# A change to a kernel

A Trainium2 kernel in raw Bass. Each change is traced through the code before it is run; then its result is given, and at the end why.

## The inputs

From the reference program:

~~~python
kernel_name = 'mk_xattn_seq_d2_seqx_r4_d86a6b'
~~~

The reference program's inputs, by name, type and shape:

~~~text
x: float32 [16, 512, 256]
ctx_1024: float32 [16, 64, 256]
itok_BxS_0_255: int32 [16, 512]
L0_xattn_gamma_q: float32 [256]
L0_xattn_gamma_kv: float32 [256]
L0_xattn_Wq: float32 [256, 256]
L0_xattn_Wk: float32 [256, 256]
L0_xattn_Wv: float32 [256, 256]
L0_xattn_Wo: float32 [256, 256]
L1_xattn_Wq: float32 [256, 256]
L1_xattn_bq: float32 [256]
L1_xattn_Wk: float32 [256, 256]
L1_xattn_bk: float32 [256]
L1_xattn_Wv: float32 [256, 256]
L1_xattn_bv: float32 [256]
L1_xattn_Wf: float32 [256, 256]
L1_xattn_bf: float32 [256]
L1_xattn_ln_gamma: float32 [256]
L1_xattn_ln_beta: float32 [256]
~~~

## The kernel

This version passes the check below. Parts that the changes do not touch are left out, as marked.

~~~python
import concourse.bass as bass
from concourse import mybir
from contextlib import ExitStack
B, T, D, K, H = 16, 512, 256, 64, 16
HD = D // H
P = 128
DC = D // P
TT = T // P
PAIRS = H // 2
HPH = H // DC
EPS_RMS = 1.1920929e-07
EPS_DEN = 1e-06
LN_EPS = 1e-05
CT = B * K // P
RING = 4
C_ID, C_HEAD, C_HALF, C_DEN, C_POS, C_END = 0, 128, 136, 138, 234, 236
def xattn_pair(nc: bass.Bass, xT, ctx, ctxT, idx, gq, gkv, wq0T, wk0T, wv0T, wo0T,
               wq1, bq1, wk1, bk1, wv1, bv1, wf1, bf1, ln_g, ln_b, consts, out):
    f32 = mybir.dt.float32
    f32r = mybir.dt.float32r
    i32 = mybir.dt.int32
    ALU = mybir.AluOpType
    ACT = mybir.ActivationFunctionType
    AX = mybir.AxisListType
    es = ExitStack()
    with es:
        def sb(name, shape, dt=f32):
            return es.enter_context(nc.sbuf_tensor(name, shape, dt))
        def sem(name):
            return es.enter_context(nc.semaphore(name))
        cst = sb("cst", [P, C_END])
        ident = cst[:, C_ID:C_ID + P]
        head_mask = cst[:, C_HEAD:C_HEAD + HPH]
        half_mask = cst[:, C_HALF:C_HALF + 2]
        den_sel = cst[:, C_DEN:C_DEN + 96].rearrange("p (s c) -> p s c", s=3)
# ... lines 36 to 44 left out
        x_ring = sb("x_ring", [P, RING, DC, T])
# ... lines 46 to 49 left out
        w_hi = {n: sb("wh_" + n, [P, DC, D], f32r) for n in ("q0", "o0", "q1")}
        w_lo = {n: sb("wl_" + n, [P, DC, D], f32r) for n in ("q0", "o0", "q1")}
        k0_hi = sb("k0_hi", [P, DC, B * K], f32r)
        k0_lo = sb("k0_lo", [P, DC, B * K], f32r)
        kb_hi = sb("kb_hi", [P, DC, HPH * K], f32r)
        kb_lo = sb("kb_lo", [P, DC, HPH * K], f32r)
# ... lines 56 to 60 left out
        x_hi = sb("x_hi", [P, DC, T], f32r)
        x_lo = sb("x_lo", [P, DC, T], f32r)
        q0_hi = sb("q0_hi", [P, DC, T], f32r)
        q0_lo = sb("q0_lo", [P, DC, T], f32r)
        w = sb("w", [P, PAIRS, T])
        den_sb = sb("den_sb", [P, T])
# ... lines 67 to 69 left out
        o_hi = sb("o_hi", [P, DC, T], f32r)
        o_lo = sb("o_lo", [P, DC, T], f32r)
        xp_hi = sb("xp_hi", [P, DC, T], f32r)
        xp_lo = sb("xp_lo", [P, DC, T], f32r)
# ... lines 74 to 88 left out
        xsq, rep_sb, oT, _, xpT, q1T, _, _ = (bufs[:, n, :].rearrange("p (c t) -> p c t", c=DC) for n in range(8))
# ... lines 90 to 102 left out
        ps = es.enter_context(nc.psum_tensor("ps", [P, 8, 512], f32))
# ... lines 104 to 111 left out
        above_ready, mask_ready, xsq_ready, xh_ready, xl_ready = map(sem, (
            "above_ready", "mask_ready", "xsq_ready", "xh_ready", "xl_ready"))
        q0_mm, q0h_ready, q0l_ready, s_mm, relu_done, w_ready = map(sem, (
            "q0_mm", "q0h_ready", "q0l_ready", "s_mm", "relu_done", "w_ready"))
        den_mm, num_mm, den_cp, denT_mm, dmin_ready, dcl_ready, rden_ready = map(sem, (
            "den_mm", "num_mm", "den_cp", "denT_mm", "dmin_ready", "dcl_ready", "rden_ready"))
        rexp_ready, rep_mm, rep_cp, o_ready, oh_ready, ol_ready = map(sem, (
            "rexp_ready", "rep_mm", "rep_cp", "o_ready", "oh_ready", "ol_ready"))
        xp_mm, xp_ready, xph_ready, xpl_ready, q1_mm, q1_ready, sc_mm = map(sem, (
            "xp_mm", "xp_ready", "xph_ready", "xpl_ready", "q1_mm", "q1_ready", "sc_mm"))
        smax_ready, sdiff_ready, ex_ready, ssum_ready, rsum_ready, enf_ready, enh_ready, en_ready = map(sem, (
            "smax_ready", "sdiff_ready", "ex_ready", "ssum_ready", "rsum_ready", "enf_ready", "enh_ready", "en_ready"))
        eT_mm, eT_ready, z_mm = map(sem, ("eT_mm", "eT_ready", "z_mm"))
# ... lines 125 to 128 left out
        FIRST_STEADY, LAST_STEADY = 2, B - 1
        def steps(engine, step):
            step(0, None, None)
            step(1, 0, None)
            with engine.Fori(FIRST_STEADY, LAST_STEADY) as i:
                step(i, i - 1, i - 2)
            step(B - 1, B - 2, B - 3, last=True)
            step(None, B - 1, B - 2)
            step(None, None, B - 1)
        def first(n):
            return isinstance(n, int) and n == 0
        def f32_view(t):
            return t.bitcast(f32)
        RESULTS = ["act"] * 4 + ["act"] * 4 + ["dve"] * 4 + ["act"] * CT + ["dve"] * CT
        K1, V1, K0, V0, VF = 0, 4, 8, 12, 12 + CT
        def copied_until(n, engine):
            return sum(e == engine for e in RESULTS[:n + 1])
        @block.sync
        def _(sp):
            def weight(name, src, done):
                sp.dma_start(raw[name], src.rearrange("(c p) e -> p c e", p=P)).then_inc(done, 16)
            def load(i):
                sp.dma_start(x_ring[:, i % RING, :, :], xT[i].rearrange("(c p) t -> p c t", p=P)).then_inc(x_in, 16)
                sp.dma_start(idx_ring[:, i % RING, :], idx[i].partition_broadcast(P)).then_inc(idx_in, 16)
            for i, v in enumerate((gq, gkv, bq1, bk1, bv1)):
                sp.dma_start(vec[:, i, :], v).then_inc(consts_in, 16)
            sp.dma_start(cst[:, :], consts).then_inc(consts_in, 16)
            weight("k1", wk1, wk1_in)
            sp.dma_start(ctxT_sb, ctxT.rearrange("(c p) n -> p c n", p=P)).then_inc(ctxT_in, 16)
            sp.dma_start(ctx_sb, ctx.rearrange("(t p) d -> p t d", p=P)).then_inc(ctx_in, 16)
            weight("v1", wv1, wv1_in)
            weight("k0", wk0T, w0_in)
# ... lines 161 to 166 left out
            for t, v in ((bf_row, bf1), (lng_row, ln_g), (lnb_row, ln_b)):
                sp.dma_start(t[:, :], v.partition_broadcast(P)).then_inc(w1_in, 16)
            sp.wait_ge(prep_act, copied_until(VF - 1, "act"))
            for half in range(2):
                for odd in range(2):
                    sp.dma_start(v0d[half * K:(half + 1) * K, odd::2, :], v0n[odd * K:(odd + 1) * K, :, :]).then_inc(v0d_in, 16)
            sp.wait_ge(x_in, 16)
            sp.wait_ge(idx_in, 16)
            load(1)
            sp.wait_ge(prep_dve, copied_until(VF + CT - 1, "dve"))
            sp.wait_ge(weights_ready, 3)
            for half in range(2):
                for odd in range(2):
                    sp.dma_start(vfd[half * K:(half + 1) * K, odd::2, :], vfn[odd * K:(odd + 1) * K, :, :]).then_inc(vfd_in, 16)
            for i in range(2, RING):
                sp.wait_ge(x_in, 16 * i)
                sp.wait_ge(idx_in, 16 * i)
                load(i)
            with sp.Fori(1, B - RING + 1) as read:
                sp.wait_ge(mask_ready, read)
                sp.wait_ge(xp_ready, read)
                sp.wait_ge(x_in, 16 * read + 16 * (RING - 1))
                sp.wait_ge(idx_in, 16 * read + 16 * (RING - 1))
                load(read + (RING - 1))
        @block.gpsimd
        def _(pool):
            G = nc.gpsimd
# ... lines 194 to 196 left out
            G.memset(k1T[:, :, B * K:], 0.0).then_inc(k1_padded, 1)
            pool.wait_ge(cms_done, CT)
            G.tensor_scalar(cmean[:, :], cms[:, :], 1.0 / D, EPS_RMS, ALU.mult, ALU.add).then_inc(cmean_done, 1)
            pool.wait_ge(cmean_done, 1)
            pool.wait_ge(half_set, 3)
            G.tensor_tensor(crs[:, :], cmean[:, :], minus_half[:, :], ALU.pow).then_inc(crs_done, 1)
            def build_kblk(f):
                for table, blk in ((k0_hi, kb_hi), (k0_lo, kb_lo)):
                    for g in range(DC):
                        i = G.tensor_tensor(blk[:, g, :].rearrange("p (h k) -> p h k", k=K),
                                            f32_view(table[:, g, bass.ts(f, K)]).unsqueeze(1).broadcast_to([P, HPH, K]),
                                            head_mask.unsqueeze(2).broadcast_to([P, HPH, K]), ALU.mult)
                i.then_inc(kblk_ready, 1)
            def build_vblk(f):
                G.tensor_tensor(vblk[:, :, :].rearrange("p c (j d) -> p c j d", j=2),
                                v0d[:, f, :].rearrange("p (c j d) -> p c j d", j=2, d=HD),
                                half_mask.unsqueeze(1).unsqueeze(3).broadcast_to([P, PAIRS, 2, HD]),
                                ALU.mult).then_inc(vblk_ready, 1)
            def split_x_lo(f):
                pool.wait_ge(xh_ready, f + 1)
                G.tensor_tensor(x_lo[:, :, :], x_ring[:, f % RING, :, :], f32_view(x_hi[:, :, :]), ALU.subtract).then_inc(xl_ready, 1)
            pool.wait_ge(consts_in, 16 * 6)
            split_x_lo(0)
            pool.wait_ge(prep_dve, copied_until(V0 - 1, "dve"))
            build_kblk(0)
            pool.wait_ge(v0d_in, 16 * 4)
            build_vblk(0)
            def step(f, b, n, last=False):
                if n is not None:
                    pool.wait_ge(var_ready, n + 1)
                    G.tensor_tensor(veps[:, :], var[:, :], ln_eps[:, :], ALU.add).then_inc(veps_ready, 1)
                    pool.wait_ge(veps_ready, n + 1)
                    G.tensor_tensor(rstd[:, :], veps[:, :], minus_half[:, 0:TT], ALU.pow).then_inc(rstd_ready, 1)
                    pool.wait_ge(rstd_ready, n + 1)
                    pool.wait_ge(nmean_ready, n + 1)
                    G.tensor_tensor(nbias[:, :], nmean[:, :], rstd[:, :], ALU.mult).then_inc(nbias_ready, 1)
                if f is not None and not last:
                    split_x_lo(f + 1)
                if n is not None:
                    pool.wait_ge(zn_ready, n + 1)
                    if not first(n):
                        pool.wait_ge(out_done, 16 * n)
                    G.tensor_tensor(zo, zn, lng_row[:, :].unsqueeze(1).broadcast_to([P, TT, D]), ALU.mult).then_inc(zg_ready, 1)
                    pool.wait_ge(zg_ready, n + 1)
                    G.tensor_tensor(zo, zo, lnb_row[:, :].unsqueeze(1).broadcast_to([P, TT, D]), ALU.add).then_inc(zo_ready, 1)
                    pool.wait_ge(zo_ready, n + 1)
                    pool.dma_start(out[n].rearrange("(j p) d -> p j d", p=P), zo).then_inc(out_done, 16)
                if f is not None and not last:
                    pool.wait_ge(s_mm, 4 * f + 4)
                    build_kblk(f + 1)
                    pool.wait_ge(num_mm, f + 1)
                    build_vblk(f + 1)
                if f is not None:
                    if b is not None:
                        pool.wait_ge(z_mm, b + 1)
                    else:
                        pool.wait_ge(vfd_in, 16 * 4)
                    G.tensor_tensor(vf_hi[:, :], vfd[:, f, :], zeros[:, :], ALU.add).then_inc(vfh_ready, 1)
            steps(pool, step)
            pool.wait_ge(out_done, 16 * B)
        @block.tensor
        def _(pe):
            mm = nc.tensor.matmul
            def result(n, parts):
                if n >= 4:
                    owner = RESULTS[n - 4]
                    pe.wait_ge(prep_act if owner == "act" else prep_dve, copied_until(n - 4, owner))
                for i, (stationary, moving, cols) in enumerate(parts):
                    last = mm(ps[:, 4 + n % 4, 0:cols], stationary, moving, start=(i == 0), stop=(i == len(parts) - 1))
                last.then_inc(prep_mm, 1)
            def transposed(n0, name, src):
                for e in range(DC):
                    for n in range(2):
                        result(n0 + 2 * e + n, [(raw[name][:, c, e * P:(e + 1) * P], src[:, c, n * 512:(n + 1) * 512], 512)
                                                for c in range(DC)])
# ... lines 272 to 277 left out
            for t in range(CT):
# ... lines 279 to 281 left out
                for c in range(DC):
                    last = nc.tensor.transpose(ps[:, t % 4, c * P:(c + 1) * P], kn[:, t, c * P:(c + 1) * P], ident)
                last.then_inc(knT_mm, 1)
            pe.wait_ge(knT_cp, CT)
            pe.wait_ge(folded, 3)
# ... lines 287 to 289 left out
            pe.wait_ge(w1_in, 16 * 6)
            pe.wait_ge(prep_act, copied_until(K0 - 1, "act"))
            for t in range(CT):
                result(VF + t, [(v1T[:, c, t * P:(t + 1) * P], raw["f1"][:, c, :], D) for c in range(DC)])
            pe.wait_ge(prep_dve, copied_until(VF + CT - 1, "dve"))
            pe.wait_ge(weights_ready, 3)
            pe.wait_ge(k1_padded, 1)
            def split_product(o, hi, lo, m_hi, m_lo, chunks):
                for n, c in enumerate(chunks):
                    mm(o, hi(c), m_hi(c), start=(n == 0), stop=False)
                    mm(o, hi(c), m_lo(c), start=False, stop=False)
                    last = mm(o, lo(c), m_hi(c), start=False, stop=(n == len(chunks) - 1))
                return last
            def project(bank0, name, m_hi, m_lo, done):
                for e in range(DC):
                    last = split_product(ps[:, bank0 + e, :],
                                         lambda c: w_hi[name][:, c, e * P:(e + 1) * P],
                                         lambda c: w_lo[name][:, c, e * P:(e + 1) * P],
                                         lambda c: m_hi[:, c, :], lambda c: m_lo[:, c, :], range(DC))
                last.then_inc(done, 1)
            def scores(f, b, pairs):
                for c in pairs:
                    if c == 2 and b is not None:
                        pe.wait_ge(xp_ready, b + 1)
                    if c >= 4 and c % 2 == 0:
                        pe.wait_ge(relu_done, 4 * f + (c - 4) // 2 + 1)
                    cols = slice((c % 4) * P, (c % 4 + 1) * P)
                    last = split_product(ps[:, c % 4, :], lambda g: kb_hi[:, g, cols], lambda g: kb_lo[:, g, cols],
                                         lambda g: q0_hi[:, g, :], lambda g: q0_lo[:, g, :], [c // 4])
                    if c % 2:
                        last.then_inc(s_mm, 1)
            def step(f, b, n, last=False):
                if f is not None:
                    pe.wait_ge(xh_ready, f + 1)
                    pe.wait_ge(xl_ready, f + 1)
                    project(0, "q0", x_hi, x_lo, q0_mm)
                if b is not None:
                    pe.wait_ge(oh_ready, 2 * b + 2)
                    pe.wait_ge(ol_ready, 2 * b + 2)
                    project(2, "o0", o_hi, o_lo, xp_mm)
                if f is not None:
                    pe.wait_ge(q0h_ready, f + 1)
                    pe.wait_ge(q0l_ready, f + 1)
                    pe.wait_ge(kblk_ready, f + 1)
                    scores(f, b, range(0, 4))
                    scores(f, b, range(4, PAIRS))
                if b is not None:
                    pe.wait_ge(xph_ready, b + 1)
                    pe.wait_ge(xpl_ready, b + 1)
                    if not first(b):
                        pe.wait_ge(zn_ready, b)
                    project(6, "q1", xp_hi, xp_lo, q1_mm)
                def numerators(g):
                    for q in range(4):
                        i = mm(ps[32 * q:32 * q + 32, 4 + g, :], vblk[:, 4 * g + q, :], w[:, 4 * g + q, :],
                               start=True, stop=True)
                    return i
                def denominators(g):
                    for q in range(4):
                        i = mm(ps[32 * q:32 * q + 32, 6, :], den_sel[:, g, :], w[:, 4 * g + q, :],
                               start=(g == 0), stop=(g == DC - 1 and q > 0))
                    return i
                if f is not None:
                    pe.wait_ge(vblk_ready, f + 1)
                    if b is not None:
                        pe.wait_ge(o_ready, 2 * b + 2)
                    pe.wait_ge(w_ready, 4 * f + 2)
                    numerators(0)
                if b is not None:
                    pe.wait_ge(q1_ready, b + 1)
                if f is not None:
                    denominators(0)
                if b is not None:
                    for j in range(TT):
                        for c in range(DC):
                            i = mm(ps[:, 7, j * P:(j + 1) * P], q1T[:, c, j * P:(j + 1) * P],
                                   k1T[:, c, bass.ds(b * K, 2 * K)], start=(c == 0), stop=(c == DC - 1))
                    i.then_inc(sc_mm, 1)
                if f is not None:
                    pe.wait_ge(w_ready, 4 * f + 4)
                    denominators(1)
                    pe.wait_ge(xsq_ready, f + 1)
                    for c in range(DC):
                        i = mm(ps[0:32, 6, :], den_sel[:, 2, :], xsq[:, c, :], start=False, stop=(c == DC - 1))
                    i.then_inc(den_mm, 1)
                    numerators(1).then_inc(num_mm, 1)
                    pe.wait_ge(den_cp, f + 1)
                    for j in range(TT):
                        i = nc.tensor.transpose(ps[:, 6, j * P:(j + 1) * P], den_sb[:, j * P:(j + 1) * P], ident)
                    i.then_inc(denT_mm, 1)
                if b is not None:
                    pe.wait_ge(en_ready, b + 1)
                    for j in range(TT):
                        i = nc.tensor.transpose(ps[:, 7, j * P:(j + 1) * P],
                                                f32_view(en[:, j, :, :]).rearrange("p a k -> p (a k)"), ident)
                    i.then_inc(eT_mm, 1)
                    if f is not None:
                        pe.wait_ge(dcl_ready, f + 1)
                    for j in range(TT):
                        if j == 2:
                            pe.wait_ge(eT_ready, b + 1)
                        for c in range(DC):
                            at = (j % 2) * D + c * P
                            mm(ps[:, 6 + j // 2, at:at + P], xpT[:, c, j * P:(j + 1) * P], ident,
                               is_transpose=True, start=(at == 0), stop=False, skip_group_check=True)
                if f is not None:
                    pe.wait_ge(rexp_ready, f + 1)
                    for g in range(DC):
                        for j in range(TT):
                            i = nc.tensor.transpose(ps[:, 2 + g, j * P:(j + 1) * P], rexp[:, j, g * P:(g + 1) * P], ident)
                        i.then_inc(rep_mm, 1)
                if b is not None:
# ... lines 402 to 410 left out
        def _(act):
            A = nc.scalar.activation
            act.wait_ge(consts_in, 16 * 6)
            act.wait_ge(ctx_in, 16)
            for t in range(CT):
                if t:
                    act.wait_ge(cms_done, t)
                A(csq, ctx_sb[:, t, :], ACT.Square, accum_out=cms[:, t:t + 1]).then_inc(cms_done, 1)
            def copy_out(n, dst, cols, func, **kw):
                act.wait_ge(prep_mm, n + 1)
                return A(dst, ps[:, 4 + n % 4, 0:cols], func, **kw)
            for n0, dst, bias in ((K1, k1T, 3), (V1, v1T, 4)):
# ... lines 423 to 426 left out
            for t in range(CT):
                act.wait_ge(knT_mm, t + 1)
                A(knT[:, :, t * P:(t + 1) * P], ps[:, t % 4, 0:D].rearrange("p (c n) -> p c n", c=DC), ACT.Copy).then_inc(knT_cp, 1)
            for e in range(DC):
                for h in range(2):
                    copy_out(K0 + 2 * e + h, k0_hi[:, e, h * 512:(h + 1) * 512], 512, ACT.Copy).then_inc(k0h_cp, 1)
            for t in range(CT):
                copy_out(V0 + t, v0n[:, t, :], D, ACT.Copy).then_inc(prep_act, 1)
            def split_x_hi(f):
                act.wait_ge(x_in, 16 * f + 16)
                if not first(f):
                    act.wait_ge(q0_mm, f)
                A(x_hi[:, :, :], x_ring[:, f % RING, :, :], ACT.Copy).then_inc(xh_ready, 1)
            def square(f, k):
                act.wait_ge(relu_done, 4 * f + k + 1)
                A(w[:, 2 * k:2 * k + 2, :], w[:, 2 * k:2 * k + 2, :], ACT.Square).then_inc(w_ready, 1)
            split_x_hi(0)
            def step(f, b, n, last=False):
                if f is not None:
                    act.wait_ge(q0_mm, f + 1)
                    A(q0_hi[:, :, :], ps[:, 0:2, :], ACT.Copy).then_inc(q0h_ready, 1)
                    if not last:
                        split_x_hi(f + 1)
                    if not first(f):
                        act.wait_ge(den_mm, f)
                    A(xsq, x_ring[:, f % RING, :, :], ACT.Square).then_inc(xsq_ready, 1)
                if n is not None:
                    act.wait_ge(z_mm, n + 1)
                    act.wait_ge(nbias_ready, n + 1)
                    if not first(n):
                        act.wait_ge(zg_ready, n)
                    for j in range(TT):
                        i = A(zn[:, j, :], ps[:, 6 + j // 2, (j % 2) * D:(j % 2 + 1) * D], ACT.Identity,
                              bias=nbias[:, j:j + 1], scale=rstd[:, j:j + 1])
                    i.then_inc(zn_ready, 1)
                if b is not None:
                    act.wait_ge(xp_ready, b + 1)
                    A(xp_hi[:, :, :], xpT, ACT.Copy).then_inc(xph_ready, 1)
                if f is not None:
                    for k in range(4):
                        square(f, k)
                if b is not None:
                    act.wait_ge(q1_mm, b + 1)
                    for e in range(DC):
                        i = A(q1T[:, e, :], ps[:, 6 + e, :], ACT.Gelu, bias=vec[:, 2, e:e + 1])
                    i.then_inc(q1_ready, 1)
                    act.wait_ge(sdiff_ready, b + 1)
                    A(ex[:, :, :], sdiff[:, :, :], ACT.Exp).then_inc(ex_ready, 1)
                if f is not None:
                    act.wait_ge(den_mm, f + 1)
                    A(den_sb[:, :], ps[:, 6, :], ACT.Copy).then_inc(den_cp, 1)
                if b is not None:
                    act.wait_ge(eT_mm, b + 1)
                    A(eT[:, :], ps[:, 7, :], ACT.Copy).then_inc(eT_ready, 1)
                if f is not None:
                    for g in range(DC):
                        act.wait_ge(rep_mm, 2 * f + g + 1)
                        A(rep_sb[:, g, :], ps[:, 2 + g, :], ACT.Copy).then_inc(rep_cp, 1)
                    for g in range(DC):
                        act.wait_ge(o_ready, 2 * f + g + 1)
                        A(o_hi[:, g, :], oT[:, g, :], ACT.Copy).then_inc(oh_ready, 1)
            steps(act, step)
        @block.vector
        def _(dve):
            V = nc.vector
            dve.wait_ge(consts_in, 16 * 6)
            dve.wait_ge(w0_in, 16 * 3)
            for n, g in (("k0", 1), ("v0", 1), ("q0", 0)):
                for c in range(DC):
                    last = V.tensor_scalar(raw[n][:, c, :], raw[n][:, c, :], vec[:, g, c:c + 1], None, ALU.mult)
                last.then_inc(folded, 1)
            dve.wait_ge(crs_done, 1)
            for t in range(CT):
# ... lines 500 to 502 left out
            for i, n in enumerate(("q0", "o0", "q1")):
                V.tensor_copy(w_hi[n][:, :, :], raw[n]).then_inc(weights_hi, 1)
                dve.wait_ge(weights_hi, i + 1)
                V.tensor_tensor(w_lo[n][:, :, :], raw[n], f32_view(w_hi[n][:, :, :]), ALU.subtract).then_inc(weights_ready, 1)
            for e in range(DC):
                for h in range(2):
                    dve.wait_ge(k0h_cp, 2 * e + h + 1)
                    V.tensor_tensor(k0_lo[:, e, h * 512:(h + 1) * 512], ps[:, 4 + (K0 + 2 * e + h) % 4, :],
                                    f32_view(k0_hi[:, e, h * 512:(h + 1) * 512]), ALU.subtract).then_inc(prep_dve, 1)
            for t in range(CT):
                dve.wait_ge(prep_mm, VF + t + 1)
                V.tensor_tensor(vfn[:, t, :], ps[:, 4 + (VF + t) % 4, 0:D], bf_row[:, :], ALU.add).then_inc(prep_dve, 1)
            def build_mask(f):
                dve.wait_ge(idx_in, 16 * f + 16)
                V.tensor_scalar(above[:, :], idx_ring[:, f % RING, :], pos, -1.0, ALU.subtract, ALU.is_ge).then_inc(above_ready, 1)
                dve.wait_ge(above_ready, f + 1)
                V.scalar_tensor_tensor(mask[:, :], idx_ring[:, f % RING, :], pos1, above[:, :], ALU.is_le, ALU.mult).then_inc(mask_ready, 1)
            build_mask(0)
            def relu_mask(f, k):
                dve.wait_ge(s_mm, 4 * f + k + 1)
                V.scalar_tensor_tensor(w[:, 2 * k:2 * k + 2, :], ps[:, 2 * (k % 2):2 * (k % 2) + 2, :], 0.0,
                                       mask[:, :].unsqueeze(1).broadcast_to([P, 2, T]), ALU.max, ALU.mult).then_inc(relu_done, 1)
            def step(f, b, n, last=False):
                if f is not None:
                    dve.wait_ge(q0h_ready, f + 1)
                    V.tensor_tensor(q0_lo[:, :, :], ps[:, 0:2, :], f32_view(q0_hi[:, :, :]), ALU.subtract).then_inc(q0l_ready, 1)
                if b is not None:
                    dve.wait_ge(xp_mm, b + 1)
                    V.tensor_tensor(xpT, ps[:, 2:4, :], x_ring[:, b % RING, :, :], ALU.add).then_inc(xp_ready, 1)
                if f is not None:
                    dve.wait_ge(mask_ready, f + 1)
                    if not first(f):
                        dve.wait_ge(num_mm, f)
                    relu_mask(f, 0)
                    relu_mask(f, 1)
                if b is not None:
                    dve.wait_ge(vfh_ready, b + 1)
                    V.tensor_tensor(vf_lo[:, :], vfd[:, b, :], f32_view(vf_hi[:, :]), ALU.subtract).then_inc(vf_ready, 1)
                    dve.wait_ge(xph_ready, b + 1)
                    V.tensor_tensor(xp_lo[:, :, :], xpT, f32_view(xp_hi[:, :, :]), ALU.subtract).then_inc(xpl_ready, 1)
                if f is not None:
                    relu_mask(f, 2)
                    relu_mask(f, 3)
                    if not last:
                        build_mask(f + 1)
                if b is not None:
                    dve.wait_ge(sc_mm, b + 1)
                    sc = ps[:, 7, :].rearrange("p (j n) -> p j n", n=P)[:, :, 0:K]
                    def per_row(t):
                        return t[:, :].unsqueeze(2).broadcast_to([P, TT, K])
                    V.tensor_reduce(smax[:, :], sc, AX.X, ALU.max).then_inc(smax_ready, 1)
                    dve.wait_ge(smax_ready, b + 1)
                    V.tensor_tensor(sdiff[:, :, :], sc, per_row(smax), ALU.subtract).then_inc(sdiff_ready, 1)
                    dve.wait_ge(ex_ready, b + 1)
                    V.tensor_reduce(ssum[:, :], ex[:, :, :], AX.X, ALU.add).then_inc(ssum_ready, 1)
                    dve.wait_ge(ssum_ready, b + 1)
                    V.reciprocal(rsum[:, :], ssum[:, :]).then_inc(rsum_ready, 1)
                    dve.wait_ge(rsum_ready, b + 1)
                    V.tensor_tensor(enf[:, :, :], ex[:, :, :], per_row(rsum), ALU.mult).then_inc(enf_ready, 1)
                    dve.wait_ge(enf_ready, b + 1)
                    V.tensor_copy(en[:, :, 0, :], enf[:, :, :]).then_inc(enh_ready, 1)
                    dve.wait_ge(enh_ready, b + 1)
                    V.tensor_tensor(en[:, :, 1, :], enf[:, :, :], f32_view(en[:, :, 0, :]), ALU.subtract).then_inc(en_ready, 1)
                if f is not None:
                    dve.wait_ge(denT_mm, f + 1)
                    dT = ps[:, 6, :].rearrange("p (j q r) -> p j q r", j=TT, q=4)
                    V.tensor_scalar(dmin[:, :], dT[:, :, 0, 4], 16.0 * EPS_DEN / D, 16.0 * EPS_DEN * EPS_RMS,
                                    ALU.mult, ALU.add).then_inc(dmin_ready, 1)
                    dve.wait_ge(dmin_ready, f + 1)
                    for g in range(DC):
                        i = V.tensor_tensor(dcl[:, :, HPH * g:HPH * (g + 1)].rearrange("p j (q i) -> p j q i", i=2),
                                            dT[:, :, :, 2 * g:2 * g + 2],
                                            dmin[:, :].unsqueeze(2).unsqueeze(3).broadcast_to([P, TT, 4, 2]), ALU.max)
                    i.then_inc(dcl_ready, 1)
                    dve.wait_ge(dcl_ready, f + 1)
                    V.reciprocal(rden[:, :, :], dcl[:, :, :]).then_inc(rden_ready, 1)
                    dve.wait_ge(rden_ready, f + 1)
# ... lines 580 to 585 left out
                    for g in range(DC):
                        dve.wait_ge(oh_ready, 2 * f + g + 1)
                        V.tensor_tensor(o_lo[:, g, :], oT[:, g, :], f32_view(o_hi[:, g, :]), ALU.subtract).then_inc(ol_ready, 1)
                if b is not None:
                    dve.wait_ge(z_mm, b + 1)
# ... lines 591 to 595 left out
                    V.tensor_tensor(mean_gap[:, :], mean_e, mean_o, ALU.subtract)
                    V.scalar_tensor_tensor(nmean2[:, :], mean_e, -1.0, mean_o, ALU.mult, ALU.subtract)
                    V.tensor_tensor(m2_sum[:, :], m2_e, m2_o, ALU.add).then_inc(parts_ready, 1)
                    dve.wait_ge(parts_ready, b + 1)
                    V.scalar_tensor_tensor(gap_sq[:, :], mean_gap[:, :], 0.25, mean_gap[:, :], ALU.mult, ALU.mult).then_inc(gap_ready, 1)
                    V.tensor_scalar(nmean[:, :], nmean2[:, :], 0.5, None, ALU.mult).then_inc(nmean_ready, 1)
                    dve.wait_ge(gap_ready, b + 1)
                    V.scalar_tensor_tensor(var[:, :], m2_sum[:, :], 1.0 / D, gap_sq[:, :], ALU.mult, ALU.add).then_inc(var_ready, 1)
            steps(dve, step)
def shape_constants():
    import numpy as np
    c = np.zeros((P, C_END), np.float32)
    r = np.arange(P)
    c[r, C_ID + r] = 1.0
    c[r, C_HEAD + r // HD] = 1.0
    c[r, C_HALF + r // K] = 1.0
    for s in range(2):
        c[r, C_DEN + 32 * s + 2 * s + r // K] = 1.0
    c[:, C_DEN + 64 + 4] = 1.0
    c[:, C_POS] = r % K
    c[:, C_POS + 1] = r % K + 1
    return c
def kernel(**inputs):
# ... lines 619 to 622 left out
    def by_partition(v):
        return np.ascontiguousarray(v.reshape(DC, P).T)
# ... lines 625 to 638 left out
    args = [nc.dram_tensor(k, v.shape, mybir.dt.from_np(v.dtype), kind="ExternalInput").ap() for k, v in arrays.items()]
    args.append(nc.dram_tensor("out", (B, T, D), mybir.dt.float32, kind="ExternalOutput").ap())
# ... lines 641 to 644 left out
~~~

## The check

Each version is built for the chip and then run in the instruction-level simulator with its race detector on. The run must end, and the outputs must be finite and agree with the reference within bounds. A version can fail by a data race, a semaphore race, a deadlock, NaN or inf, wrong values, a read of memory that it has not written, or a refusal by the build. The simulator fills memory that was never written with NaN and refuses most reads of bytes that still belong to an earlier tile. The race detector takes semaphore waits and drains, with what follows from them, as order. Queue order serves between TensorE's matmuls and transposes, except in the row-tile case below; on another engine it does not order a compute instruction's write after an earlier compute instruction's read, whatever the distance. It also counts as data races, when nothing orders them, two engines on one PSUM bank and 32-partition quadrant, reads included; two matmuls from different row tiles of one tiling mode into one bank and quadrant; and two Pool instructions in which different Q7 cores both read or both write the same 16 partitions, the cores being counted from each operand's start partition. A wait on an engine's compute instruction covers its earlier compute instructions. Most reads of SBUF or PSUM bytes last written under another tensor's name are refused, padding included.

## Change 1, to the kernel above

~~~diff
--- before.py
+++ after.py
@@ -135,6 +135,18 @@
             step(B - 1, B - 2, B - 3, last=True)
             step(None, B - 1, B - 2)
             step(None, None, B - 1)
+        def steps_turned(engine, head, tail):
+            head(0, None)
+            tail(0, None)
+            head(1, 0)
+            tail(1, 0)
+            head(FIRST_STEADY, FIRST_STEADY - 1)
+            with engine.Fori(FIRST_STEADY, LAST_STEADY) as i:
+                tail(i, i - 1)
+                head(i + 1, i)
+            tail(B - 1, B - 2, last=True)
+            head(None, B - 1)
+            tail(None, B - 1)
         def first(n):
             return isinstance(n, int) and n == 0
         def f32_view(t):
@@ -183,8 +195,8 @@
                 sp.wait_ge(idx_in, 16 * i)
                 load(i)
             with sp.Fori(1, B - RING + 1) as read:
+                sp.wait_ge(xp_ready, 2 * read)
                 sp.wait_ge(mask_ready, read)
-                sp.wait_ge(xp_ready, read)
                 sp.wait_ge(x_in, 16 * read + 16 * (RING - 1))
                 sp.wait_ge(idx_in, 16 * read + 16 * (RING - 1))
                 load(read + (RING - 1))
@@ -213,8 +225,8 @@
                                 half_mask.unsqueeze(1).unsqueeze(3).broadcast_to([P, PAIRS, 2, HD]),
                                 ALU.mult).then_inc(vblk_ready, 1)
             def split_x_lo(f):
-                pool.wait_ge(xh_ready, f + 1)
-                G.tensor_tensor(x_lo[:, :, :], x_ring[:, f % RING, :, :], f32_view(x_hi[:, :, :]), ALU.subtract).then_inc(xl_ready, 1)
+                pool.wait_ge(xh_ready, 2 * f + 2)
+                G.tensor_tensor(x_lo[:, :, :], x_ring[:, f % RING, :, :], f32_view(x_hi[:, :, :]), ALU.subtract).then_inc(xl_ready, 2)
             pool.wait_ge(consts_in, 16 * 6)
             split_x_lo(0)
             pool.wait_ge(prep_dve, copied_until(V0 - 1, "dve"))
@@ -294,51 +306,46 @@
             pe.wait_ge(prep_dve, copied_until(VF + CT - 1, "dve"))
             pe.wait_ge(weights_ready, 3)
             pe.wait_ge(k1_padded, 1)
-            def split_product(o, hi, lo, m_hi, m_lo, chunks):
-                for n, c in enumerate(chunks):
-                    mm(o, hi(c), m_hi(c), start=(n == 0), stop=False)
-                    mm(o, hi(c), m_lo(c), start=False, stop=False)
-                    last = mm(o, lo(c), m_hi(c), start=False, stop=(n == len(chunks) - 1))
-                return last
-            def project(bank0, name, m_hi, m_lo, done):
-                for e in range(DC):
-                    last = split_product(ps[:, bank0 + e, :],
-                                         lambda c: w_hi[name][:, c, e * P:(e + 1) * P],
-                                         lambda c: w_lo[name][:, c, e * P:(e + 1) * P],
-                                         lambda c: m_hi[:, c, :], lambda c: m_lo[:, c, :], range(DC))
-                last.then_inc(done, 1)
+            def project(bank0, name, m_hi, m_lo, ready_hi, ready_lo, i, done):
+                for c in range(DC):
+                    pe.wait_ge(ready_hi, 2 * i + c + 1)
+                    pe.wait_ge(ready_lo, 2 * i + c + 1)
+                    for e in range(DC):
+                        o = ps[:, bank0 + e, :]
+                        hi, lo = (t[name][:, c, e * P:(e + 1) * P] for t in (w_hi, w_lo))
+                        mm(o, hi, m_hi[:, c, :], start=(c == 0), stop=False)
+                        mm(o, lo, m_hi[:, c, :], start=False, stop=False)
+                        last = mm(o, hi, m_lo[:, c, :], start=False, stop=(c == DC - 1))
+                        if c == DC - 1:
+                            last.then_inc(done, 1)
             def scores(f, b, pairs):
                 for c in pairs:
+                    if c < DC:
+                        pe.wait_ge(q0h_ready, 2 * f + c + 1)
+                        pe.wait_ge(q0l_ready, 2 * f + c + 1)
                     if c == 2 and b is not None:
-                        pe.wait_ge(xp_ready, b + 1)
+                        pe.wait_ge(xp_ready, 2 * b + 2)
                     if c >= 4 and c % 2 == 0:
                         pe.wait_ge(relu_done, 4 * f + (c - 4) // 2 + 1)
                     cols = slice((c % 4) * P, (c % 4 + 1) * P)
-                    last = split_product(ps[:, c % 4, :], lambda g: kb_hi[:, g, cols], lambda g: kb_lo[:, g, cols],
-                                         lambda g: q0_hi[:, g, :], lambda g: q0_lo[:, g, :], [c // 4])
+                    o, g = ps[:, c % 4, :], c // 4
+                    mm(o, kb_hi[:, g, cols], q0_hi[:, g, :], start=True, stop=False)
+                    mm(o, kb_lo[:, g, cols], q0_hi[:, g, :], start=False, stop=False)
+                    last = mm(o, kb_hi[:, g, cols], q0_lo[:, g, :], start=False, stop=True)
                     if c % 2:
                         last.then_inc(s_mm, 1)
             def step(f, b, n, last=False):
                 if f is not None:
-                    pe.wait_ge(xh_ready, f + 1)
-                    pe.wait_ge(xl_ready, f + 1)
-                    project(0, "q0", x_hi, x_lo, q0_mm)
-                if b is not None:
-                    pe.wait_ge(oh_ready, 2 * b + 2)
-                    pe.wait_ge(ol_ready, 2 * b + 2)
-                    project(2, "o0", o_hi, o_lo, xp_mm)
-                if f is not None:
-                    pe.wait_ge(q0h_ready, f + 1)
-                    pe.wait_ge(q0l_ready, f + 1)
+                    project(0, "q0", x_hi, x_lo, xh_ready, xl_ready, f, q0_mm)
+                if b is not None:
+                    project(2, "o0", o_hi, o_lo, oh_ready, ol_ready, b, xp_mm)
+                if f is not None:
                     pe.wait_ge(kblk_ready, f + 1)
-                    scores(f, b, range(0, 4))
-                    scores(f, b, range(4, PAIRS))
-                if b is not None:
-                    pe.wait_ge(xph_ready, b + 1)
-                    pe.wait_ge(xpl_ready, b + 1)
+                    scores(f, b, range(PAIRS))
+                if b is not None:
                     if not first(b):
                         pe.wait_ge(zn_ready, b)
-                    project(6, "q1", xp_hi, xp_lo, q1_mm)
+                    project(6, "q1", xp_hi, xp_lo, xph_ready, xpl_ready, b, q1_mm)
                 def numerators(g):
                     for q in range(4):
                         i = mm(ps[32 * q:32 * q + 32, 4 + g, :], vblk[:, 4 * g + q, :], w[:, 4 * g + q, :],
@@ -346,7 +353,7 @@
                     return i
                 def denominators(g):
                     for q in range(4):
-                        i = mm(ps[32 * q:32 * q + 32, 6, :], den_sel[:, g, :], w[:, 4 * g + q, :],
+                        i = mm(ps[32 * q:32 * q + 32, 0, :], den_sel[:, g, :], w[:, 4 * g + q, :],
                                start=(g == 0), stop=(g == DC - 1 and q > 0))
                     return i
                 if f is not None:
@@ -355,11 +362,10 @@
                         pe.wait_ge(o_ready, 2 * b + 2)
                     pe.wait_ge(w_ready, 4 * f + 2)
                     numerators(0)
+                    pe.wait_ge(relu_done, 4 * f + 3)
+                    denominators(0)
                 if b is not None:
                     pe.wait_ge(q1_ready, b + 1)
-                if f is not None:
-                    denominators(0)
-                if b is not None:
                     for j in range(TT):
                         for c in range(DC):
                             i = mm(ps[:, 7, j * P:(j + 1) * P], q1T[:, c, j * P:(j + 1) * P],
@@ -370,28 +376,29 @@
                     denominators(1)
                     pe.wait_ge(xsq_ready, f + 1)
                     for c in range(DC):
-                        i = mm(ps[0:32, 6, :], den_sel[:, 2, :], xsq[:, c, :], start=False, stop=(c == DC - 1))
+                        i = mm(ps[0:32, 0, :], den_sel[:, 2, :], xsq[:, c, :], start=False, stop=(c == DC - 1))
                     i.then_inc(den_mm, 1)
                     numerators(1).then_inc(num_mm, 1)
                     pe.wait_ge(den_cp, f + 1)
                     for j in range(TT):
-                        i = nc.tensor.transpose(ps[:, 6, j * P:(j + 1) * P], den_sb[:, j * P:(j + 1) * P], ident)
+                        i = nc.tensor.transpose(ps[:, 0, j * P:(j + 1) * P], den_sb[:, j * P:(j + 1) * P], ident)
                     i.then_inc(denT_mm, 1)
-                if b is not None:
+                def back(j):
+                    for c in range(DC):
+                        at = (j % 2) * D + c * P
+                        mm(ps[:, 6 + j // 2, at:at + P], xpT[:, c, j * P:(j + 1) * P], ident,
+                           is_transpose=True, start=(at == 0), stop=False, skip_group_check=True)
+                if b is not None:
+                    back(0)
+                    back(1)
                     pe.wait_ge(en_ready, b + 1)
                     for j in range(TT):
                         i = nc.tensor.transpose(ps[:, 7, j * P:(j + 1) * P],
                                                 f32_view(en[:, j, :, :]).rearrange("p a k -> p (a k)"), ident)
                     i.then_inc(eT_mm, 1)
-                    if f is not None:
-                        pe.wait_ge(dcl_ready, f + 1)
-                    for j in range(TT):
-                        if j == 2:
-                            pe.wait_ge(eT_ready, b + 1)
-                        for c in range(DC):
-                            at = (j % 2) * D + c * P
-                            mm(ps[:, 6 + j // 2, at:at + P], xpT[:, c, j * P:(j + 1) * P], ident,
-                               is_transpose=True, start=(at == 0), stop=False, skip_group_check=True)
+                    pe.wait_ge(eT_ready, b + 1)
+                    back(2)
+                    back(3)
                 if f is not None:
                     pe.wait_ge(rexp_ready, f + 1)
                     for g in range(DC):
@@ -435,16 +442,17 @@
             def split_x_hi(f):
                 act.wait_ge(x_in, 16 * f + 16)
                 if not first(f):
-                    act.wait_ge(q0_mm, f)
-                A(x_hi[:, :, :], x_ring[:, f % RING, :, :], ACT.Copy).then_inc(xh_ready, 1)
+                    act.wait_ge(q0_mm, 2 * f)
+                A(x_hi[:, :, :], x_ring[:, f % RING, :, :], ACT.Copy).then_inc(xh_ready, 2)
             def square(f, k):
                 act.wait_ge(relu_done, 4 * f + k + 1)
                 A(w[:, 2 * k:2 * k + 2, :], w[:, 2 * k:2 * k + 2, :], ACT.Square).then_inc(w_ready, 1)
             split_x_hi(0)
             def step(f, b, n, last=False):
                 if f is not None:
-                    act.wait_ge(q0_mm, f + 1)
-                    A(q0_hi[:, :, :], ps[:, 0:2, :], ACT.Copy).then_inc(q0h_ready, 1)
+                    for g in range(DC):
+                        act.wait_ge(q0_mm, 2 * f + g + 1)
+                        A(q0_hi[:, g, :], ps[:, g, :], ACT.Copy).then_inc(q0h_ready, 1)
                     if not last:
                         split_x_hi(f + 1)
                     if not first(f):
@@ -460,21 +468,26 @@
                               bias=nbias[:, j:j + 1], scale=rstd[:, j:j + 1])
                     i.then_inc(zn_ready, 1)
                 if b is not None:
-                    act.wait_ge(xp_ready, b + 1)
-                    A(xp_hi[:, :, :], xpT, ACT.Copy).then_inc(xph_ready, 1)
-                if f is not None:
-                    for k in range(4):
-                        square(f, k)
-                if b is not None:
-                    act.wait_ge(q1_mm, b + 1)
+                    for g in range(DC):
+                        act.wait_ge(xp_ready, 2 * b + g + 1)
+                        A(xp_hi[:, g, :], xpT[:, g, :], ACT.Copy).then_inc(xph_ready, 1)
+                if f is not None:
+                    square(f, 0)
+                    square(f, 1)
+                if b is not None:
                     for e in range(DC):
+                        act.wait_ge(q1_mm, 2 * b + e + 1)
                         i = A(q1T[:, e, :], ps[:, 6 + e, :], ACT.Gelu, bias=vec[:, 2, e:e + 1])
                     i.then_inc(q1_ready, 1)
+                if f is not None:
+                    square(f, 2)
+                    square(f, 3)
+                if b is not None:
                     act.wait_ge(sdiff_ready, b + 1)
                     A(ex[:, :, :], sdiff[:, :, :], ACT.Exp).then_inc(ex_ready, 1)
                 if f is not None:
                     act.wait_ge(den_mm, f + 1)
-                    A(den_sb[:, :], ps[:, 6, :], ACT.Copy).then_inc(den_cp, 1)
+                    A(den_sb[:, :], ps[:, 0, :], ACT.Copy).then_inc(den_cp, 1)
                 if b is not None:
                     act.wait_ge(eT_mm, b + 1)
                     A(eT[:, :], ps[:, 7, :], ACT.Copy).then_inc(eT_ready, 1)
@@ -522,13 +535,15 @@
                 dve.wait_ge(s_mm, 4 * f + k + 1)
                 V.scalar_tensor_tensor(w[:, 2 * k:2 * k + 2, :], ps[:, 2 * (k % 2):2 * (k % 2) + 2, :], 0.0,
                                        mask[:, :].unsqueeze(1).broadcast_to([P, 2, T]), ALU.max, ALU.mult).then_inc(relu_done, 1)
-            def step(f, b, n, last=False):
-                if f is not None:
-                    dve.wait_ge(q0h_ready, f + 1)
-                    V.tensor_tensor(q0_lo[:, :, :], ps[:, 0:2, :], f32_view(q0_hi[:, :, :]), ALU.subtract).then_inc(q0l_ready, 1)
-                if b is not None:
-                    dve.wait_ge(xp_mm, b + 1)
-                    V.tensor_tensor(xpT, ps[:, 2:4, :], x_ring[:, b % RING, :, :], ALU.add).then_inc(xp_ready, 1)
+            def head(f, b):
+                if f is not None:
+                    for g in range(DC):
+                        dve.wait_ge(q0h_ready, 2 * f + g + 1)
+                        V.tensor_tensor(q0_lo[:, g, :], ps[:, g, :], f32_view(q0_hi[:, g, :]), ALU.subtract).then_inc(q0l_ready, 1)
+                if b is not None:
+                    for g in range(DC):
+                        dve.wait_ge(xp_mm, 2 * b + g + 1)
+                        V.tensor_tensor(xpT[:, g, :], ps[:, 2 + g, :], x_ring[:, b % RING, g, :], ALU.add).then_inc(xp_ready, 1)
                 if f is not None:
                     dve.wait_ge(mask_ready, f + 1)
                     if not first(f):
@@ -538,13 +553,15 @@
                 if b is not None:
                     dve.wait_ge(vfh_ready, b + 1)
                     V.tensor_tensor(vf_lo[:, :], vfd[:, b, :], f32_view(vf_hi[:, :]), ALU.subtract).then_inc(vf_ready, 1)
-                    dve.wait_ge(xph_ready, b + 1)
-                    V.tensor_tensor(xp_lo[:, :, :], xpT, f32_view(xp_hi[:, :, :]), ALU.subtract).then_inc(xpl_ready, 1)
+                    for g in range(DC):
+                        dve.wait_ge(xph_ready, 2 * b + g + 1)
+                        V.tensor_tensor(xp_lo[:, g, :], xpT[:, g, :], f32_view(xp_hi[:, g, :]), ALU.subtract).then_inc(xpl_ready, 1)
                 if f is not None:
                     relu_mask(f, 2)
                     relu_mask(f, 3)
-                    if not last:
-                        build_mask(f + 1)
+            def tail(f, b, last=False):
+                if f is not None and not last:
+                    build_mask(f + 1)
                 if b is not None:
                     dve.wait_ge(sc_mm, b + 1)
                     sc = ps[:, 7, :].rearrange("p (j n) -> p j n", n=P)[:, :, 0:K]
@@ -565,7 +582,7 @@
                     V.tensor_tensor(en[:, :, 1, :], enf[:, :, :], f32_view(en[:, :, 0, :]), ALU.subtract).then_inc(en_ready, 1)
                 if f is not None:
                     dve.wait_ge(denT_mm, f + 1)
-                    dT = ps[:, 6, :].rearrange("p (j q r) -> p j q r", j=TT, q=4)
+                    dT = ps[:, 0, :].rearrange("p (j q r) -> p j q r", j=TT, q=4)
                     V.tensor_scalar(dmin[:, :], dT[:, :, 0, 4], 16.0 * EPS_DEN / D, 16.0 * EPS_DEN * EPS_RMS,
                                     ALU.mult, ALU.add).then_inc(dmin_ready, 1)
                     dve.wait_ge(dmin_ready, f + 1)
@@ -601,7 +618,7 @@
                     V.tensor_scalar(nmean[:, :], nmean2[:, :], 0.5, None, ALU.mult).then_inc(nmean_ready, 1)
                     dve.wait_ge(gap_ready, b + 1)
                     V.scalar_tensor_tensor(var[:, :], m2_sum[:, :], 1.0 / D, gap_sq[:, :], ALU.mult, ALU.add).then_inc(var_ready, 1)
-            steps(dve, step)
+            steps_turned(dve, head, tail)
 def shape_constants():
     import numpy as np
     c = np.zeros((P, C_END), np.float32)
~~~

### Trace

1. Hunks, in order.
 - `steps_turned` is added, used for DVE only.
 - The SP loop waits `xp_ready` at `2 * read`, and its wait order changes.
 - Pool `split_x_lo` waits `xh_ready` 2f+2 and adds 2 to `xl_ready`.
 - PE `project` puts the chunk outermost, waits per chunk and increments per bank. `scores` inlines the split product.
 - The denominators, the `xsq` matmul, the den transposes, `den_sb` and `dT` move from bank 6 to bank 0. `denominators(0)` moves before the `q1_ready` wait.
 - `back(0)` and `back(1)` move before `en_ready`, and the `dcl_ready` wait goes.
 - ACT copies `q0_hi` and `xp_hi` by halves, and Gelu moves between squares 1 and 2.
 - DVE `step` splits into `head` and `tail`, with `q0_lo`, `xpT` and `xp_lo` by halves.

2. Does the turned DVE sequence cover the same steps? The old one is 0, 1, Fori 2..14, 15, (None,15). The new one is head0 tail0 head1 tail1 head2. Then trip i=2 runs tail(2,1), head(3,2); i=8 runs tail(8,7), head(9,8); i=14 runs tail(14,13), head(15,14). Last come tail(15,14,last), head(None,15), tail(None,15). The order is identical. `build_mask(f + 1)` heads the tail, where it followed `relu_mask(f, 3)` before. Its `mask` write still follows the `above_ready` wait, which covers that relu's read.

3. Semaphore totals.
 - `xh_ready` and `xl_ready` gain 2 per f, and PE waits 2f+1 and 2f+2: for f=0 the waits 1 and 2 are met by 2.
 - `q0_mm`, `xp_mm` and `q1_mm` gain one per e at c=1, so 2 per step. ACT's `q0_mm, 2 * f` for `x_hi(f)` is 2 at f=1 and 30 at f=15, which is the whole previous projection.
 - `q0h`, `q0l`, `xp`, `xph` and `xpl` gain one per g.
 - `oh_ready` and `ol_ready` already gained two.
 - SP at read=1 waits `xp_ready` 2 (b=0 complete) and loads x 4 into slot 0; at read=12 it waits 24 and loads x 15 into slot 3, last used by b=11. The ACT and Pool reads of that slot precede the o0 projection through PE's `xsq_ready` and `xl_ready` waits.

4. `project(0, ...)` now writes banks 0 and 1 after chunk-0 waits only. Who last read them? Bank 0 was read by DVE through `dT`, and PE ended the previous step at `pe.wait_ge(rexp_ready, f + 1)`. The writer of `rexp` is partly left out (lines 580 to 585), but it stands after `dve.wait_ge(rden_ready, f + 1)`, hence after both `dT` reads. Bank 1 was read by `relu_mask(f, 2)`, covered by `relu_done` 4f+3. At f=0 the prep reads are covered by `knT_cp`.

5. `project(2, ...)` writes banks 2 and 3 after only `oh_ready` 2b+1 and `ol_ready` 2b+1. Could ACT's `rep_sb[:, 1, :]` copy still be reading bank 3? ACT issues both rep copies before `o_hi[:, 0, :]`, and a wait on an engine's compute instruction covers its earlier compute instructions, so 2b+1 covers the bank 3 read. The second chunk's operands have their own 2b+2 waits.

6. `project(6, ...)` writes banks 6 and 7 after `zn_ready` b. `zn` comes after `nbias_ready`, which follows DVE's variance and so the statistics of z. Bank 6 no longer holds den. For b=0 the prep waits cover the old readers.

7. Accumulation. Within `project`, c=0 starts bank 0 then bank 1, and c=1 adds to each. The Trainium skill's PSUM page says `first_mm` clears only its own bank and the quadrants written, so the two open groups do not clear each other. The three products hi·hi, lo·hi and hi·lo are the earlier set, in `scores` too.

8. Bank conflicts between halves. `q0_mm` 2f+1 follows the last bank 0 matmul; ACT reads bank 0 while PE writes bank 1. DVE reads bank 0 after `q0h_ready` 2f+1, when ACT is on bank 1. Scores c=0 overwrites bank 0 after `q0h` and `q0l` 2f+1; c=1 takes bank 1 after 2f+2. c=2 waits `xp_ready` 2b+2, covering DVE's reads of banks 2 and 3. c=4 uses `q0_hi[:, 1, :]`, already awaited at c=1. Gelu e=0 reads bank 6 while PE finishes bank 7.

9. Does `denominators(0)` overwrite live scores in bank 0? Bank 0 last held c=4, read by `relu_mask(f, 2)` on banks 0 and 1. The line `pe.wait_ge(relu_done, 4 * f + 3)` closes exactly that read; for f=0 the value is 3, for f=15 it is 63. `relu_mask(f, 3)` reads banks 2 and 3, so it may run alongside. `w_ready` 4f+2 covers w[0..3]. `start=(g == 0)` opens each of four quadrants, g=1 and the `xsq` matmul add, and nothing else writes bank 0 between. All the matmuls contract 128 partitions, so no row tiles differ.

10. The den read-out: ACT reads bank 0 after `den_mm`, the transposes wait `den_cp`, DVE reads after `denT_mm`. Every reference to this result (matmul, copy, transpose, `dT`) names bank 0, so none is stale.

11. `back(0)` and `back(1)` write bank 6 before `en_ready`. Gelu's read of bank 6 is closed by `q1_ready`; DVE reads only bank 7 for `sc`. The bank 6 start at `at == 0` clears bank 6 alone, and the `en` transposes touch bank 7. Their source `xpT` is complete: PE waited `xph_ready` 2b+2, which ACT posts after `xp_ready` 2b+2, also when f is None. `back(2)` waits `eT_ready`. The removed `dcl_ready` wait protected bank 6 from overwriting `dT`, which now lies in bank 0 (step 4).

12. WAR on SBUF halves. `q0_hi` is rewritten after `q0_mm`, later in PE order than the previous scores. `xp_hi` and `xpT` are rewritten behind `xp_mm` of the new b, after the old q1 and back matmuls; ACT's old read of `xpT` was awaited through `xph_ready`. `x_lo` is rewritten behind `xh_ready` 2f+2, itself behind `q0_mm` 2f. `xp_lo` waits the matching half.

13. Deadlock, middle step f=8, b=7. PE q1 needs `xph` and `xpl`; DVE gives `xpl` before relu 2. PE waits `w_ready` 34 (squares 0, 1), then `relu_done` 35, which needs only `s_mm` 35. ACT's Gelu needs `q1_mm` 15 and 16, issued before those waits. Squares 2 and 3 need `relu_done` 35 and 36, with no demand on `sc`. `sc_mm` then follows `q1_ready`, Exp follows `sdiff_ready`, den copy follows `den_mm`, and PE meets `den_cp`. `vfh_ready` 8 comes from Pool's step 7, whose `z_mm` 7 is from PE step 7. No cycle appears, nor at the ends, where the missing parts are skipped on all engines.

14. Left out: the z product (402 to 410), `rexp` and `oT` (580 to 585) and the statistics (591 to 595). The diff leaves them unchanged; the verdict rests on the printed lines.

15. Weighing: all counts agree, and each early write has a covering wait. The riskiest new access is `denominators(0)` into bank 0, closed by `pe.wait_ge(relu_done, 4 * f + 3)`, with the later `dT` read closed by `rexp_ready`. The forecast is a pass.

Verdict before the run: it passes the check (chance of passing: 91 in 100).

### Result

The version passed the check.

## Why change 1 passed

A near version failed with a data race:

~~~text
PsumBankConflict: PSUM bank conflict (core 0): PE WRITE(ps) and the earlier Activation READ(ps) both use PSUM bank 1, partitions 0-31, and nothing orders them: the earlier instruction is Activation instruction #39 and engine PE is only synchronized with Activation instructions through #38.
Prior Instruction I-1162 : ACT Activation wait:S[q0_mm]>=2 out=[dt.float32r@q0_hi_set+512:[[1024, 128], [1, 512]]] in=[dt.float32@ps_set+512:[[4096, 128], [1, 512]], 0, 1, 0] func=ActivationFunctionType.Copy  update:S[q0h_ready]++1
[cut]
~~~

From that version to this one:

~~~diff
--- before.py
+++ after.py
@@ -196,6 +196,6 @@
                 load(i)
             with sp.Fori(1, B - RING + 1) as read:
+                sp.wait_ge(xp_ready, 2 * read)
                 sp.wait_ge(mask_ready, read)
-                sp.wait_ge(xp_ready, 2 * read)
                 sp.wait_ge(x_in, 16 * read + 16 * (RING - 1))
                 sp.wait_ge(idx_in, 16 * read + 16 * (RING - 1))
@@ -321,7 +321,7 @@
             def scores(f, b, pairs):
                 for c in pairs:
-                    if c == 0 or c == HPH // 2:
-                        pe.wait_ge(q0h_ready, 2 * f + c // 4 + 1)
-                        pe.wait_ge(q0l_ready, 2 * f + c // 4 + 1)
+                    if c < DC:
+                        pe.wait_ge(q0h_ready, 2 * f + c + 1)
+                        pe.wait_ge(q0l_ready, 2 * f + c + 1)
                     if c == 2 and b is not None:
                         pe.wait_ge(xp_ready, 2 * b + 2)
~~~

The riskiest place is `scores` at c=1. `project` left q0 for chunk g in bank g, ACT and DVE read it there, and c=1 overwrites bank 1 with `start=True`.

In the near version c=1 had no wait of its own. Its `q0h_ready` and `q0l_ready` waits stood at c=0 (value 2f+1) and c=4 (value 2f+2). The second protected the operand `q0_hi[:, 1, :]` but came after bank 1 was already rewritten.

Its message shows this. The earlier instruction is the ACT Copy with `wait:S[q0_mm]>=2`, reading `ps_set+512` into `q0_hi_set+512`: f=0, g=1. It is #39, and PE was synchronized only through #38, by program order the g=0 copy that c=0 awaits. The PE write is not printed; it is likely the first c=1 matmul. DVE's `q0_lo` read of bank 1 was equally exposed.

Here `if c < DC` waits for 2f+c+1, so c=1 waits for 2 at f=0 on both semaphores, after both readers. In the kernel before the change, PE awaited the whole copy (`q0h_ready, f + 1`, `q0l_ready, f + 1`) before any score.

The deciding rule is the checker's, seen in the message; the Trainium skill's PSUM page also makes two engines on one bank and quadrant a hardware error on the chip. The swapped SP waits are both still met before `load`.

The trace in hindsight. The forecast was right. Step 8 decided it: "c=1 takes bank 1 after 2f+2" is the very order the near version lacked, though the final step named `denominators(0)` in bank 0 as the riskiest access instead.

Step 13 is false in "`relu_done` 35, which needs only `s_mm` 35": in DVE order that relu also stands behind `vfh_ready` 8 and `xph_ready` 16. Both are met independently of PE's `relu_done` 35 wait, so no cycle follows.

Steps 4 and 6 rest partly on left-out lines, those for `rexp` and for the statistics. The pass settles their ordering doubts, and that of the moved `back(0)` and `back(1)`, for the simulator only.

To carry over. When a whole-result wait is split into per-chunk waits, place each wait before the first write that reuses the PSUM bank its readers use, as well as before the first use of the copied operand; here the bank was reused at c=1 and the operand at c=4.
